# A change to a kernel

A Trainium2 kernel in raw Bass. Each change is traced through the code before it is run; then its result is given, and at the end why.

## The inputs

The reference program's inputs, by name, type and shape:

~~~text
x: float32 [4, 64, 128, 128]
L0_conv_w_qkv: float32 [128, 64]
L0_conv_gamma1: float32 [128]
L0_conv_beta1: float32 [128]
L0_conv_pos_relative: float32 [16, 255]
L0_conv_gate_qr: float32 [1]
L0_conv_gate_kr: float32 [1]
L0_conv_gate_v_pos: float32 [1]
L0_conv_gate_v: float32 [1]
L0_conv_gamma_att: float32 [24]
L0_conv_beta_att: float32 [24]
L0_conv_gamma_v: float32 [16]
L0_conv_beta_v: float32 [16]
L1_conv_weight: float32 [64, 64, 3, 3]
L1_conv_pg_weight: float32 [27, 64, 3, 3]
L1_conv_pg_bias: float32 [27]
L2_conv_weight_loc: float32 [64, 64, 3, 3]
L2_conv_weight_L: float32 [64, 64, 9, 9]
L2_conv_bias_loc: float32 [64]
L2_conv_bias_ro: float32 [64]
L2_conv_eps_w: float32 [64, 64, 9]
L2_conv_eps_b: float32 [64]
L3_conv_W1: float32 [64, 64]
L3_conv_b1: float32 [64]
L3_conv_W2: float32 [576, 64]
L3_conv_b2: float32 [576]
L3_conv_alpha: float32 []
~~~

## The kernel

This version passes the check below. Parts that the changes do not touch are left out, as marked.

~~~python
import concourse.bass as bass
from concourse import mybir
from contextlib import ExitStack
import numpy as np
F32 = mybir.dt.float32
BF16 = mybir.dt.bfloat16
I32 = mybir.dt.int32
ALU = mybir.AluOpType
ACT = mybir.ActivationFunctionType
AX = mybir.AxisListType
B, C, H, W = 4, 64, 128, 128
HW = H * W
# ... lines 13 to 15 left out
KK = 9
STEPS = 5
NSEQ = 8
# ... lines 19 to 24 left out
class Steps:
    def __init__(self, eng, sem, start=0):
        self.eng, self.sem, self.start, self.n = eng, sem, start, 0
    def add(self, ins):
        ins.then_inc(self.sem, 1)
        self.n += 1
    def wait(self):
        self.eng.wait_ge(self.sem, self.start + self.n)
    def run(self, ins):
        self.add(ins)
        self.wait()
class Env:
# ... lines 37 to 47 left out
    def settled(self, eng):
        eng.wait_ge(self.loaded, self.loads)
    def sb(self, name, shape, dt=F32):
        return self.ctx.enter_context(self.nc.sbuf_tensor(name, shape, dt))
def load_constants(env, const_dram):
    nc = env.nc
    loaded = env.loaded = env.ctx.enter_context(nc.semaphore("const_loaded"))
    env.loads = 16 * len(const_dram)
    with nc.Block() as block:
        @block.sync
        def _(sp):
            for dst, src in const_dram:
                sp.dma_start(dst, src).then_inc(loaded, 16)
            sp.wait_ge(loaded, 16 * len(const_dram))
def image_stats(env, x):
    nc = env.nc
    here, stated, link = env.sem("half_loaded0"), env.sem("half_stated"), env.sem("stats_chain")
    here1 = env.sem("half_loaded1")
    with (
        nc.sbuf_tensor("st_x", [128, 2, HALF * W], F32) as xs,
        nc.sbuf_tensor("st_s", [128, 16, 6], F32) as st,
        nc.Block() as block,
    ):
# ... lines 71 to 81 left out
        def _(dve):
            c = Steps(dve, link)
            for b in range(B):
# ... lines 85 to 89 left out
                c.wait()
def group_norm(env, layer):
    nc = env.nc
    moments, summed, var_ready, rooted, link = (env.sem(n) for n in ("gn_moments", "gn_summed", "gn_var", "gn_root", "gn_chain"))
    with (
        nc.sbuf_tensor(f"gn_t{layer}", [128, 4, B], F32) as t,
        nc.psum_tensor(f"gn_p{layer}", [128, 2 * B], F32) as ps,
        nc.Block() as block,
    ):
        mean, var = env.mv[:, :, 0], env.mv[:, :, 1]
        @block.vector
        def _(dve):
            c = Steps(dve, link)
# ... lines 103 to 111 left out
            c.run(nc.vector.reciprocal(env.gsc[:, :], t[:, 0, :]))
            c.run(nc.vector.scalar_tensor_tensor(out=env.gsh[:, :], in0=t[:, 1, :], scalar=-1.0, in1=env.gsc[:, :],
# ... lines 114 to 123 left out
def qkv_stats(env, x):
    nc = env.nc
    N = 2048
    ITER = B * HW // N
    PAIRS = HW // N // 2
    loaded = [env.sem("x_loaded0"), env.sem("x_loaded1")]
    normed, projected, rectified, stated, link, rooted = (
        env.sem(n) for n in ("x_normed", "qkv_projected", "qkv_rectified", "qkv_stated", "qkv_chain", "qkv_root"))
    kept = env.sem("stats_kept")
    with (
        nc.sbuf_tensor("qs_x", [64, 2, N], F32) as xs,
        nc.sbuf_tensor("qs_n", [64, 2, N], F32) as xn,
        nc.sbuf_tensor("qs_y", [128, 2, N], F32) as ys,
        nc.sbuf_tensor("qs_st", [128, ITER // 2, 48], F32) as st,
        nc.sbuf_tensor("qs_now", [128, 8, 6], F32) as now,
        nc.psum_tensor("qs_p", [128, 2, N], F32) as ps,
        nc.Block() as block,
    ):
        @block.sync
        def _(sp):
            with sp.Fori(0, B) as b, sp.Fori(0, PAIRS) as g:
                for s in range(2):
                    sp.wait_ge(normed, (b * PAIRS + g) * 2)
                    sp.dma_start(xs[:, s, :], x.rearrange("b c h w -> b c (h w)")[b, :, bass.ds(g * (2 * N) + s * N, N)]
                                 ).then_inc(loaded[s], 16)
        @block.scalar
        def _(act):
            with act.Fori(0, ITER // 2) as i:
                act.wait_ge(stated, i * 8)
                for s in range(2):
                    for q in range(4):
                        act.wait_ge(projected, i * 8 + 4 * s + q + 1)
# ... lines 156 to 158 left out
        def _(pe):
            with pe.Fori(0, ITER // 2) as i:
                for s in range(2):
                    pe.wait_ge(normed, i * 2 + s + 1)
                    pe.wait_ge(rectified, i * 8)
                    for q in range(4):
                        nc.tensor.matmul(ps[:, s, 512 * q:512 * q + 512], env.wqkv[:, :], xn[:, s, 512 * q:512 * q + 512],
                                         start=True, stop=True).then_inc(projected, 1)
        @block.vector
        def _(dve):
            with dve.Fori(0, B) as b, dve.Fori(0, PAIRS) as g:
                i = b * PAIRS + g
                for s in range(2):
                    dve.wait_ge(loaded[s], (i + 1) * 16)
                    dve.wait_ge(projected, i * 8)
                    nc.vector.tensor_scalar(xn[:, s, :], xs[:, s, :], env.gsc[0:64, bass.ds(b, 1)],
                                            env.gsh[0:64, bass.ds(b, 1)], ALU.mult, ALU.add).then_inc(normed, 1)
# ... lines 176 to 183 left out
            nc.vector.bn_aggr(env.tmp[:, 0:2], st[:, :, :].rearrange("p a b -> p (a b)")).then_inc(link, 1)
    eps_added = env.sem("bn1_eps")
    u = env.tmp
    with nc.Block() as block:
        @block.vector
        def _(dve):
            c = Steps(dve, link, 1)
# ... lines 191 to 200 left out
def attention_stats(env, x, posrev, v_dram):
    nc = env.nc
    NG = W // 4
    PER = NG // 2
    img = [env.sem("image_loaded0"), env.sem("image_loaded1")]
    pos_in, tables_made, tables_kept, bc_made, bc_kept, ones_set = (
        env.sem(n) for n in ("pos_loaded", "pos_grams", "pos_kept", "bc_made", "bc_kept", "ones_set"))
    staged, projected, evacuated, affine, grammed, used, v_scaled, v_stored, link, plink = (
        env.sem(n) for n in ("group_staged", "group_projected", "group_evacuated", "qk_affine", "grammed", "grams_used",
                             "v_affine", "v_stored", "grams_chain", "v_chain"))
    v_ready = env.sem("v_evacuated")
    v_stored1 = env.sem("v_stored1")
    with ExitStack() as m:
        sb = lambda n, s, d=F32: m.enter_context(nc.sbuf_tensor(n, s, d))
        xi = sb("as_x", [64, 2, H, W])
        xw = sb("as_w", [64, 2, 2, 4, 128])
        yt = sb("as_y", [128, 2, 2, 4, 66])
        vt = sb("as_v", [128, 2, 4 * HEADS, 9])
        pt = sb("as_pt", [128, 8, HEADS, 128])
        bq = sb("as_bq", [128, 2, 32, 33])
        s66, t66 = sb("as_s66", [128, 66]), sb("as_t66", [128, 66])
        sv, tv = sb("as_sv", [128, 64]), sb("as_tv", [128, 64])
# ... lines 223 to 233 stand in the diff
                sp.dma_start(pt[:, :, h, :], bass.AP(tensor=posrev.tensor, offset=0, ap=[[1, 128], [255, 8], [1, 128]])
                             ).then_inc(pos_in, 16)
            def load_image(b):
                sp.dma_start(xi[:, b % 2, :, :].rearrange("c h w -> c (h w)"), x[b].rearrange("c h w -> c (h w)")
                             ).then_inc(img[b % 2], 16)
            load_image(0)
            for b in range(B):
                if b + 1 < B:
                    if b >= 1:
                        sp.wait_ge(staged, b * PER * 4)
                    load_image(b + 1)
                with sp.Fori(0, PER) as i:
                    for s in range(2):
                        u = (b * PER + i) * 2 + s
                        sp.wait_ge(v_scaled, u + 1)
                        sp.dma_start(v_dram[b, bass.ds(i * 2 + s, 1), :, :].rearrange("o p f -> (o p) f"),
                                     vt[:, s, :, :].rearrange("p a c -> p (a c)")
                                     ).then_inc((v_stored, v_stored1)[s], 16)
            sp.wait_ge(v_stored, 16 * B * PER)
            sp.wait_ge(v_stored1, 16 * B * PER)
        @block.gpsimd
        def _(pool):
            c = Steps(pool, ones_set)
            c.add(nc.gpsimd.memset(vt[:, :, :, 8], 1.0))
            c.add(nc.gpsimd.memset(one[:, :], 1.0))
            c.add(nc.gpsimd.memset(yt[:, :, :, :, :].rearrange("p s k n f -> p (s k n) f")[:, :, 32:66:33], 1.0))
            c.add(nc.gpsimd.memset(acc[:, :, :], 0.0))
            pool.wait_ge(bc_kept, 1)
            with pool.Fori(0, B) as b, pool.Fori(0, PER) as i:
                for s in range(2):
                    u = (b * PER + i) * 2 + s
                    pool.wait_ge(v_ready, u + 1)
                    v = vt[:, s, :, 0:8].rearrange("p (n h) c -> p n h c", n=4)
                    bc = lambda t: t[:, :].rearrange("p (o h c) -> p o h c", o=1, c=8).broadcast_to([128, 4, 8, 8])
                    nc.gpsimd.tensor_tensor(v, v, bc(sv), ALU.mult).then_inc(plink, 1)
                    pool.wait_ge(plink, u + 1)
                    nc.gpsimd.tensor_tensor(v, v, bc(tv), ALU.add).then_inc(v_scaled, 1)
        @block.scalar
        def _(act):
            act.wait_ge(ones_set, 4)
            with act.Fori(0, B) as b:
                if True:
                    with act.Fori(0, PER) as i:
                        for s in range(2):
                            u = (b * PER + i) * 2 + s
# ... lines 279 to 285 stand in the diff
                                if k == 0:
                                    act.wait_ge((v_stored, v_stored1)[s], (b * PER + i) * 16)
                                    nc.scalar.activation(vt[:, s, :, 0:8].rearrange("p (n h) c -> p n h c", n=4),
                                                         src[:, :, 64:128].rearrange("p n (h c) -> p n h c", c=8),
                                                         ACT.Relu).then_inc(v_ready, 1)
        @block.tensor
        def _(pe):
            pe.wait_ge(pos_in, 16 * HEADS)
            pe.wait_ge(ones_set, 4)
            nc.tensor.matmul(pb[:, 0, 0:128], env.s1[:, 0:1].broadcast_to([128, 128]), env.ident[:, :], start=True, stop=True)
            nc.tensor.matmul(pb[:, 0, 128:256], env.t1[:, 0:1].broadcast_to([128, 128]), env.ident[:, :], start=True, stop=True
                             ).then_inc(bc_made, 1)
            for r in range(8):
                if r < 2:
                    pe.wait_ge(bc_kept, 1)
                else:
                    pe.wait_ge(tables_kept, r - 1)
                qk, a0 = r // 4, (r % 4) * 8
                for a in range(8):
                    for j in range(4):
                        p = 4 * (a0 + a) + j
                        w = pt[:, 4 * qk:4 * qk + 4, :, 127 - p].rearrange("p c h -> p (c h)")
                        nc.tensor.matmul(pb[32 * j:32 * j + 32, r % 2, 33 * a:33 * a + 32], w, w, start=True, stop=True,
                                         tile_position=(0, 32 * j))
# ... lines 310 to 335 stand in the diff
            dve.wait_ge(bc_made, 1)
            for src, a, b in ((0, s66, sv), (128, t66, tv)):
                c.add(nc.vector.memset(ones_cols(a[:, :]), 1.0 if src == 0 else 0.0))
                c.add(nc.vector.tensor_copy(a[:, :].rearrange("p (q f) -> p q f", q=2)[:, :, 0:32],
                                            pb[:, 0, src:src + 64].rearrange("p (q f) -> p q f", q=2)))
                c.add(nc.vector.tensor_copy(b[:, :], pb[:, 0, src + 64:src + 128]))
            c.wait()
            nc.vector.memset(env.tmp[:, 15:16], 0.0).then_inc(bc_kept, 1)
            for r in range(8):
                dve.wait_ge(tables_made, r + 1)
                qk, a0 = r // 4, (r % 4) * 8
                nc.vector.tensor_tensor(bq[:, qk, a0:a0 + 8, :], pb[:, r % 2, 0:264].rearrange("p (a f) -> p a f", a=8),
                                        env.same_head[:, :].rearrange("p (o f) -> p o f", o=1).broadcast_to([128, 8, 33]),
# ... lines 349 to 389 stand in the diff
            c.wait()
    attention_scales(env)
def attention_scales(env):
    nc = env.nc
    summed, var_ready, rooted, const_ready, const_made, link = (
        env.sem(n) for n in ("mom_summed", "att_var", "att_root", "att_const", "att_const_bc", "att_chain"))
    count = float(B * W * H * H)
    with ExitStack() as m:
        t = m.enter_context(nc.sbuf_tensor("sc_t", [128, 8, 3], F32))
        ps = m.enter_context(nc.psum_tensor("sc_p", [128, 512], F32))
        block = m.enter_context(nc.Block())
        @block.tensor
        def _(pe):
            nc.tensor.matmul(ps[:, 0:6], env.headsum[:, :], env.mom[:, :, :].rearrange("p a b -> p (a b)"),
                             start=True, stop=True).then_inc(summed, 1)
            pe.wait_ge(const_ready, 1)
            nc.tensor.matmul(ps[:, 16:24], env.tmp[0:8, 0:1].broadcast_to([8, 128]), env.ident[0:8, 0:8],
                             start=True, stop=True).then_inc(const_made, 1)
        @block.scalar
        def _(act):
            act.wait_ge(var_ready, 1)
            nc.scalar.activation(t[:, 4, :], t[:, 3, :], ACT.Sqrt).then_inc(rooted, 1)
        @block.vector
        def _(dve):
            c = Steps(dve, link)
# ... lines 415 to 421 left out
            c.wait()
# ... lines 423 to 441 left out
            c.wait()
            c.add(nc_.tensor_scalar(env.ab[:, 0:2], env.alpha[:, :], env.s1[0:64, 0:1], None, ALU.mult))
            c.add(nc_.tensor_scalar(env.ab[:, 2:4], env.alpha[:, :], env.t1[0:64, 0:1], None, ALU.mult))
            c.wait()
def split_qk(env, x, y1, y2):
    nc = env.nc
    N = 8 * H
    PER = W // 16
    img = [env.sem("image_loaded0"), env.sem("image_loaded1")]
    staged, projected, rectified, scaled, high, rest, middle, low = (
        env.sem(n) for n in ("sp_staged", "sp_projected", "sp_rectified", "sp_scaled", "sp_high", "sp_rest", "sp_middle", "sp_low"))
    stored = [env.sem("parts_stored0"), env.sem("parts_stored1")]
    with ExitStack() as m:
        sb = lambda n, s, d=F32: m.enter_context(nc.sbuf_tensor(n, s, d))
        xi = sb("sp_x", [64, 2, H, W])
        xw = sb("sp_w", [64, 2, N])
# ... lines 458 to 461 left out
        ps = m.enter_context(nc.psum_tensor("sp_ps", [128, 2, N], F32))
        block = m.enter_context(nc.Block())
        @block.sync
        def _(sp):
            def load_image(b):
                sp.dma_start(xi[:, b % 2, :, :].rearrange("c h w -> c (h w)"), x[b].rearrange("c h w -> c (h w)")
                             ).then_inc(img[b % 2], 16)
            load_image(0)
            for b in range(B):
                if b + 1 < B:
                    if b >= 1:
                        sp.wait_ge(staged, b * PER * 2)
                    load_image(b + 1)
                with sp.Fori(0, PER) as i:
                    for s in range(2):
                        u = (b * PER + i) * 2 + s
# ... lines 478 to 484 left out
            for s in range(2):
                sp.wait_ge(stored[s], 48 * B * PER)
        @block.vector
        def _(dve):
            with dve.Fori(0, 2) as bb:
                for par in range(2):
                    b = bb * 2 + par
                    with dve.Fori(0, PER) as i:
                        v = b * PER + i
                        for s in range(2):
                            dve.wait_ge(img[par], (bb + 1) * 16)
                            dve.wait_ge(projected, 2 * v)
                            nc.vector.tensor_scalar(xw[:, s, :].rearrange("c (w h) -> c w h", h=H),
                                                    xi[:, par, :, bass.ds((i * 2 + s) * 8, 8)].rearrange("c h w -> c w h"),
                                                    env.gsc[0:64, bass.ds(b, 1)], env.gsh[0:64, bass.ds(b, 1)],
                                                    ALU.mult, ALU.add).then_inc(staged, 1)
                        for s in range(2):
# ... lines 502 to 504 left out
                            for a in range(2):
                                from_z = z[:, s, :].rearrange("c (w h e) -> c e h w", w=8, e=2) if a else z[:, s, :]
                                nc.vector.tensor_scalar(val[:, s, a, :].rearrange("c (e h w) -> c e h w", w=8, e=2) if a else val[:, s, a, :],
                                                        from_z, env.ab[:, a:a + 1], env.ab[:, 2 + a:3 + a],
                                                        ALU.mult, ALU.add).then_inc(scaled, 1)
                        for s in range(2):
                            dve.wait_ge(scaled, 4 * v + 2 * s + 2)
# ... lines 512 to 516 left out
        def _(pe):
            with pe.Fori(0, B * PER) as v:
                for s in range(2):
                    pe.wait_ge(staged, 2 * v + s + 1)
                    pe.wait_ge(rectified, 2 * v)
                    for n in range(2):
                        last = nc.tensor.matmul(ps[:, s, 512 * n:512 * n + 512], env.wqkv[:, :],
                                                xw[:, s, 512 * n:512 * n + 512], start=True, stop=True)
                    last.then_inc(projected, 1)
        @block.scalar
        def _(act):
            with act.Fori(0, B * PER) as v:
                for s in range(2):
                    act.wait_ge(projected, 2 * v + s + 1)
                    act.wait_ge(scaled, 4 * v)
                    nc.scalar.activation(z[:, s, :], ps[0:64, s, :], ACT.Relu).then_inc(rectified, 1)
                for s in range(2):
                    act.wait_ge(scaled, 4 * v + 2 * s + 2)
# ... lines 535 to 540 left out
        def _(pool):
            with pool.Fori(0, B * PER) as v:
# ... lines 543 to 546 left out
def attention(env, posrev, picks, y1, y2, v_dram, av_d, den_d, vp_d):
    nc = env.nc
    N = NSEQ * H
# ... lines 550 to 562 left out
    GROUPS = ((0, 3), (24, 2), (40, 1))
    PLACES = [4 * (r % 4) + r // 4 for r in range(16)]
    with ExitStack() as m:
        sb = lambda n, s, d=F32: m.enter_context(nc.sbuf_tensor(n, s, d))
# ... lines 567 to 577 left out
        pb = sb("at_pb", [48, 3, 255], BF16)
# ... lines 579 to 584 left out
        pp = lambda n, w: m.enter_context(nc.psum_tensor(n, [128, w, 512], F32))
        pq, ptt, prr, pvv = pp("at_pq", 2), pp("at_pt", 2), pp("at_prr", 2), pp("at_pvv", 2)
        block = m.enter_context(nc.Block())
        rows = lambda y, t0, nt, r0, c: y[t0:t0 + nt, r0:r0 + c * HEADS, :]
        @block.sync
        def _(sp):
# ... lines 591 to 597 left out
            for r0, r1, t in ((0, 24, 0), (24, 40, 1), (40, 48, 2)):
                sp.dma_start(rel[r0:r1, :], pb[r0:r1, t, :]).then_inc(posd, 16)
                sp.dma_start(rel[48 + r0:48 + r1, 1:255], pb[r0:r1, t, 0:254]).then_inc(posd, 16)
# ... lines 601 to 620 left out
            def store(k, s):
                sp.wait_ge(av_out, 4 * k + 4)
                sp.wait_ge(vp_out, 4 * k + 4)
                for j in range(4):
                    src = o1[32 * j:32 * j + 9, s, :, :]
                    every4 = lambda d: d.rearrange("r (a f) p -> r a f p", f=4)[:, :, j, :]
                    sp.dma_start(every4(av_d[bass.ds(k, 1)].rearrange("o c h n p -> (o c) (h n) p")), src[0:8]
                                 ).then_inc(stored[s], 16)
                    sp.dma_start(every4(den_d[bass.ds(k, 1)].rearrange("o h n p -> o (h n) p")), src[8:9]
# ... lines 630 to 647 left out
            with sp.Fori(1, NBLK // 2 - 1) as v:
# ... lines 649 to 657 left out
        def _(pool):
            def place(u, e):
                pool.wait_ge(mt_out, u + 1)
                nc.gpsimd.tensor_tensor(md[:, e, :, :], mt[:, e, :].rearrange("p (o c) -> p o c", o=1).broadcast_to([64, 16, 32]),
                                        own[:, :].rearrange("p (r o) -> p r o", o=1).broadcast_to([64, 16, 32]), ALU.mult
# ... lines 663 to 668 left out
            with pool.Fori(0, 2 * NBLK - 1) as v:
# ... lines 670 to 672 left out
        def stream(eng, work, start, end):
            start()
            work(0, 0, True, False)
            with eng.Fori(0, NBLK // 2 - 1) as v:
# ... lines 677 to 681 left out
        def _(pe):
            def qk(k, s, q, ts):
                for t in ts:
                    n = 16 * k + 4 * q + t
                    if isinstance(n, int) and n < 2:
# ... lines 687 to 690 left out
                    for e in range(4):
                        nh = 16 * q + 4 * t + e
                        c = slice((nh % NSEQ) * H, (nh % NSEQ) * H + H)
                        last = nc.tensor.matmul(pq[:, t % 2, 128 * e:128 * e + 128], kb[96:120, s, nh // NSEQ, c],
                                                aq[96:120, s, nh // NSEQ, c], start=True, stop=True, tile_position=(96, 0))
                    last.then_inc(qk_done, 1)
            def arrivals(k, s, loads=LOADS):
                return 16 * loads * (k // 2 + 1) if isinstance(k, int) else (k - s) * (8 * loads) + 16 * loads
            def transposed_maxima(k, s, q):
                u = 4 * k + q
                pe.wait_ge(maxed, 4 * u + 4)
                if not (isinstance(u, int) and u < 1):
                    pe.wait_ge(subbed, 4 * u - 1)
                nc.tensor.matmul(ptt[0:64, q % 2, 0:128], mx[:, q % 2, :], env.ident[:, :], start=True, stop=True).then_inc(mt_done, 1)
            def spread(k, s, q, t):
                u = 4 * k + q
                pe.wait_ge(placed, u + 1)
                if not (isinstance(u, int) and u < 1 and t < 2):
# ... lines 709 to 711 left out
            def times_v(k, s, q, t):
                u = 4 * k + q
                if t == 0:
                    pe.wait_ge(v_arrived[s], 32 * (k // 2 + 1) if isinstance(k, int) else (k - s) * 16 + 32)
# ... lines 716 to 719 left out
                for j in range(4):
                    nh = 16 * q + 4 * t + j
                    at = ((nh % NSEQ) * HEADS + nh // NSEQ) * 9
                    last = nc.tensor.matmul(pvv[32 * j:32 * j + 9, 0, 128 * t:128 * t + 128], vt[:, s, at:at + 9],
                                            X[:, s, nh // 2, :, nh % 2], start=True, stop=True, tile_position=(0, 32 * j))
                if t == 3:
                    last.then_inc(av_done, 1)
            def times_vpos(k, s, f, half):
# ... lines 728 to 732 left out
                for i in range(4 * half, 4 * half + 4):
                    for j in range(4):
                        p = 32 * j + 8 * f + i
                        last = nc.tensor.matmul(pvv[32 * j:32 * j + 8, 1, 64 * i:64 * i + 64], pv[:, :, 127 - p],
                                                X[:, s, :, p, :], start=True, stop=True, tile_position=(0, 32 * j))
                if half == 1:
                    last.then_inc(vp_done, 1)
            def relative(k, s, r):
# ... lines 741 to 745 left out
                for i in range(4):
                    p = 8 * PLACES[r] + 2 * i
                    last = nc.tensor.matmul(prr[:, r % 2, 128 * i:128 * i + 128], rel[:, 127 - p:255 - p],
                                            a[0:96, s, :, :, p // 2, :].rearrange("c e h n -> c (e h) n"), start=True, stop=True)
                last.then_inc(rel_done, 1)
# ... lines 751 to 813 left out
        def _(dve):
            def work(k, s, first, final):
                for q in range(4):
                    prev = (k, s, q - 1) if q else (k - 1, 1 - s, 3)
                    for t in range(4):
# ... lines 819 to 822 left out
                        for i in range(2):
                            x2 = X[:, s, 8 * q + 2 * t + i, :, :]
                            last = nc.vector.scalar_tensor_tensor(
                                out=x2, in0=pq[:, t % 2, 256 * i:256 * i + 256].rearrange("p (e b) -> p b e", e=2),
                                scalar=env.hconst[:, h:h + 1], in1=x2, op0=ALU.add, op1=ALU.add)
                        last.then_inc(added, 1)
# ... lines 829 to 844 left out
            def combine(k, s, q):
                u = 4 * k + q
                dve.wait_ge(mt_done, u + 1)
                if not (isinstance(u, int) and u < 2):
                    dve.wait_ge(placed, u - 1)
                nc.vector.tensor_reduce(mt[:, q % 2, :], ptt[0:64, q % 2, 0:128].rearrange("p (g c) -> p c g", c=32),
                                        AX.X, ALU.max, negate=True).then_inc(mt_out, 1)
# ... lines 852 to 928 left out
def normalise_attention(env, av_d, den_d, vp_d, zav_d, zvp_d):
    nc = env.nc
    N = 2 * NSEQ * H
    PER = 4
    loaded = [env.sem("nz_loaded0"), env.sem("nz_loaded1")]
    stored = [env.sem("nz_stored0"), env.sem("nz_stored1")]
    den_in, turned, den_out = env.sem("sums_loaded"), env.sem("sums_inverted"), env.sem("sums_stored")
    av_ready, vp_ready, stated, kept, link = (
        env.sem(n) for n in ("nz_av", "nz_vp", "nz_stated", "nz_kept", "nz_chain"))
    summed, var_ready, rooted = env.sem("z_summed"), env.sem("z_var"), env.sem("z_root")
    with ExitStack() as m:
# ... lines 940 to 945 left out
        ps = m.enter_context(nc.psum_tensor("nz_ps", [128, 512], F32))
        block = m.enter_context(nc.Block())
        def load(eng, b, i, s):
            for half in range(2):
                for e in range(2):
                    k = b * 16 + half * 8 + i * 2 + e
                    dst = lambda d: d[64 * half:64 * half + 64, s, e * 1024:e * 1024 + 1024]
                    src = lambda d: d[bass.ds(k, 1)].rearrange("o c h n p -> (o h) c (n p)")
                    eng.dma_start(dst(av), src(av_d)).then_inc(loaded[s], 16)
                    eng.dma_start(dst(vp), src(vp_d)).then_inc(loaded[s], 16)
                    eng.dma_start(dst(den), den_d[bass.ds(k, 1)].rearrange("o h n p -> (o h) (n p)")
                                  .rearrange("h (c f) -> h c f", c=1).broadcast_to([HEADS, VD, NSEQ * H])).then_inc(loaded[s], 16)
# ... lines 958 to 970 left out
        def _(act):
# ... lines 972 to 980 left out
            for s in range(2):
                act.wait_ge(stored[s], 32 * B * PER // 2)
# ... lines 983 to 985 left out
        def _(pool):
            with pool.Fori(0, B * PER // 2) as v:
                for s in range(2):
                    pool.wait_ge(loaded[s], (v + 1) * 12 * 16)
                    nc.gpsimd.tensor_tensor(vp[:, s, :], vp[:, s, :], den[:, s, :], ALU.mult).then_inc(vp_ready, 1)
        @block.vector
        def _(dve):
            dve.wait_ge(den_in, 16)
            nc.vector.reciprocal(inv[:, :, :], inv[:, :, :]).then_inc(turned, 1)
            with dve.Fori(0, B * PER // 2) as v:
                for s in range(2):
                    u = 2 * v + s
                    dve.wait_ge(loaded[s], (v + 1) * 12 * 16)
# ... lines 999 to 1036 left out
def add_attention(env, x, zav_d, zvp_d, x1):
    nc = env.nc
    P = H // 2
    loaded = [env.sem("aa_loaded0"), env.sem("aa_loaded1")]
    stored = [env.sem("aa_stored0"), env.sem("aa_stored1")]
    scaled, mixed, summed, stated, aggregated, kept = (
        env.sem(n) for n in ("aa_scaled", "aa_mixed", "aa_summed", "aa_stated", "aa_aggr", "aa_kept"))
# ... lines 1044 to 1102 left out
def load_padded(sp, xp, x, b, sem, read=None):
    img = x[bass.ds(b, 1)].rearrange("o c h w -> (o c) h w")
# ... lines 1105 to 1118 left out
def convolve(nc, out, weights, xp, row, steps=None):
    for i in range(6):
        ky, kx = i // 3 * 2, i % 3
        last = nc.tensor.matmul(out, weights[:, i, :], xp[:, row + ky:row + ky + 4, kx:kx + W] if isinstance(row, int) else xp[:, bass.ds(row + ky, 4), kx:kx + W], start=(i == 0), stop=(i == 5))
    return last
def deformable(env, x1, pgw, dcw, table, x2, wst, bias, st, gsc2, gsh2, x3):
    nc = env.nc
    G = H // 4
    NP = G // 2
    x_in = [env.sem(f"xp_loaded{q}") for q in range(4)]
    wl, cleared, link, normed = (env.sem(n) for n in ("dcw_loaded", "borders_cleared", "dc_chain", "xp_normed"))
    xt_done, xt_out, t_stored, z_stored = (env.sem(n) for n in ("xt_done", "xt_out", "table_stored", "table_zeroed"))
    next_in, next_normed, piece_turned, piece_out = (
        env.sem(n) for n in ("next_rows_loaded", "next_rows_normed", "piece_turned", "piece_out"))
    conv_done, conv_out, prt_done, mask_out, idx_ready = (
        env.sem(n) for n in ("offsets_done", "offsets_out", "offsets_turned", "mask_out", "indices_ready"))
# ... lines 1135 to 1146 left out
        env.sem(n) for n in ("cv_rows_normed", "cv_done", "cv_out", "x3_stated", "x3_kept"))
    moments, summed, var_ready, rooted, gn_link, gn_ready = (
        env.sem(n) for n in ("x2_moments", "x2_summed", "x2_var", "x2_root", "x2_chain", "x2_scales"))
    edge = env.sem("cv_edge_rows_normed")
    with ExitStack() as m:
# ... lines 1152 to 1163 left out
        base0, base = sb("dc_base0", [128, 4, 2, KK]), sb("dc_base", [128, 4, 2, KK])
# ... lines 1165 to 1176 left out
        ps = m.enter_context(nc.psum_tensor("dc_ps", [128, 5, 512], F32))
# ... lines 1178 to 1180 left out
        def pairs(eng, b, params, consume, early=lambda b: None, late=lambda b: None):
# ... lines 1182 to 1201 left out
        def _(sp):
# ... lines 1203 to 1239 left out
            for b in range(B):
# ... lines 1241 to 1259 left out
                def consume(g, s, i):
# ... lines 1261 to 1269 left out
                    if more and s == 0:
                        last = isinstance(g, int) and g == G - 2
# ... lines 1272 to 1300 left out
        def _(act):
# ... lines 1302 to 1306 left out
            for b in range(B):
# ... lines 1308 to 1318 left out
                def consume(g, s, i):
                    n = b * G + g
                    if b:
# ... lines 1322 to 1324 left out
                        t = nc.scalar.activation(cvx[:, s, :, 1:W + 1], cvx[:, s, :, 1:W + 1], ACT.Identity, bias=gsh2[:, b - 1:b],
                                                 scale=gsc2[:, b - 1:b])
# ... lines 1327 to 1334 left out
                    if more and s == 0:
                        act.wait_ge(next_in, 32 * (b * NP + i + 1))
                        nc.scalar.activation(nxt[:, :, :], nxt[:, :, :], ACT.Identity, bias=env.gsh[:, b + 1:b + 2],
                                             scale=env.gsc[:, b + 1:b + 2]).then_inc(next_normed, 1)
# ... lines 1339 to 1527 left out
def bayes_weights(env, ins, wst, bias):
    nc = env.nc
    loaded, e_ready, e_done, l_done, link = (env.sem(n) for n in ("bw_loaded", "bw_abs", "bw_exp", "bw_ln", "bw_chain"))
    with (
        nc.sbuf_tensor("bw_L", [128, C, KK, KK], F32) as L,
        nc.sbuf_tensor("bw_loc", [128, C, KK], F32) as loc,
        nc.sbuf_tensor("bw_eps", [128, C, KK], F32) as eps,
        nc.sbuf_tensor("bw_low", [128, KK, KK], F32) as low,
        nc.sbuf_tensor("bw_d", [128, C * KK + 1], F32) as d,
        nc.sbuf_tensor("bw_e", [128, C * KK + 1], F32) as e,
        nc.sbuf_tensor("bw_s", [128, C, KK], F32) as acc,
        nc.Block() as block,
    ):
        N = C * KK
# ... lines 1542 to 1585 left out
def convolution(env, x2, x3, wst, bias, st, gsc2, gsh2):
    nc = env.nc
    G = H // 4
    b = B - 1
    x_in = [env.sem(f"cv_x_loaded{q}") for q in range(4)]
    normed, link, conv_done, o_out, stated, kept = (
        env.sem(n) for n in ("cv_x_normed", "cv_chain", "cv_done", "cv_out", "x3_stated", "x3_kept"))
# ... lines 1593 to 1668 left out
def dynamic_filters(env, ins, x3, out):
    nc = env.nc
    CH, GR, R = 4, 4, 8
    N = R // 2 * W
    BANKS, RING, LAG = 5, 15, 6
    GROUPS = [(b, step, g) for b in range(B) for step in range(STEPS) for g in range(GR)]
# ... lines 1675 to 1680 left out
    w_in, normed, link = (env.sem(n) for n in ("df_w_loaded", "df_normed", "df_chain"))
# ... lines 1682 to 1687 left out
    rooted, logged, seeded, checked, scaled, refined, moved, stepout, o_out = (env.sem(n) for n in (
# ... lines 1689 to 1691 left out
    with ExitStack() as m:
# ... lines 1693 to 1702 left out
        py = m.enter_context(nc.psum_tensor("df_py", [128, N], F32))
        pn = m.enter_context(nc.psum_tensor("df_pn", [128, N], F32))
# ... lines 1705 to 1716 left out
        def wait_update(eng, n):
            b, step, g = GROUPS[n // CH]
# ... lines 1719 to 1772 left out
        def _(pe):
            def hid(n):
                b, step, g = GROUPS[n // CH]
# ... lines 1776 to 1784 left out
            def tap(n, k):
# ... lines 1786 to 1790 left out
                if k < 6:
                    p = slice(64 * (k % 2), 64 * (k % 2) + 64)
                    nc.tensor.matmul(pk[:, j % BANKS, :], wp[p, k // 2, :], t[p, n % 2, :], start=True, stop=True,
                                     tile_position=(64 * (k % 2), 0)).then_inc(tapped, 1)
                else:
                    nc.tensor.matmul(pk[:, j % BANKS, :], ws[:, k - 6, :], t[:, n % 2, :], start=True, stop=True).then_inc(tapped, 1)
            def sums(n):
# ... lines 1798 to 1800 left out
                for k in range(6):
                    s = k % 2
                    nc.tensor.matmul(py[64 * s:64 * s + 64, :], pair[:, :], pr[:, (KK * n + k) % RING, :], start=(k < 2), stop=False,
                                     tile_position=(0, 64 * s))
                for s in range(2):
                    last = nc.tensor.matmul(py[64 * s:64 * s + 64, :], env.ident[:, 64 * s:64 * s + 64],
# ... lines 1807 to 1811 left out
                for s in range(2):
                    last = nc.tensor.matmul(pn[64 * s:64 * s + 64, :], pair[:, :], sq[:, (KK * n + s) % RING, :], start=True, stop=True,
                                            tile_position=(0, 64 * s))
# ... lines 1815 to 1828 left out
        def _(act):
# ... lines 1830 to 1869 left out
            for n in range(NC):
                q, c = n // CH, n % CH
                for k in range(KK):
# ... lines 1873 to 1881 left out
                    if q >= 2 and (c, k) == (3, 2):
                        b, step, g = GROUPS[q - 2]
# ... lines 1884 to 1890 left out
            def add(n, into, other, earlier=0):
                pool.wait_ge(squared, KK * n + other + 1)
                if earlier:
                    pool.wait_ge(nadded, 6 * n + earlier)
                a = sq[:, (KK * n + into) % RING, :]
                nc.gpsimd.tensor_tensor(a, a, sq[:, (KK * n + other) % RING, :], ALU.add).then_inc(nadded, 1)
# ... lines 1897 to 1900 left out
            def scale(n):
                q, i = n // CH, n % CH
                pool.wait_ge(seeded, 2 * q + i // 2 + 1)
                pool.wait_ge(yjoined, n + 1)
                y = yr[:, q % 2, i, :]
                nc.gpsimd.tensor_tensor(y, y, inv[:, i, :], ALU.mult).then_inc(scaled, 1)
# ... lines 1907 to 1993 left out
        env = Env(nc, ctx)
        env.vecs = env.sb("vecs", [128, NVEC])
        env.mv = env.sb("mv", [128, B, 2])
        env.gsc = env.sb("gsc", [128, B])
        env.gsh = env.sb("gsh", [128, B])
        env.gavg = env.sb("gavg", [128, 128])
        env.ident = env.sb("ident", [128, 128])
        env.headsum = env.sb("headsum", [128, 128])
        env.same_head = env.sb("same_head", [128, 33])
        env.wqkv = env.sb("wqkv", [64, O2])
        env.s1 = env.sb("s1", [128, 1])
        env.t1 = env.sb("t1", [128, 1])
        env.tmp = env.sb("tmp", [128, 16])
        env.mom = env.sb("mom", [128, 3, 2])
        env.hconst = env.sb("hconst", [128, HEADS])
        env.alpha = env.sb("alpha", [64, 2])
        env.ab = env.sb("ab", [64, 4])
        env.vavg = env.sb("vavg", [128, 128])
        env.zc = env.sb("zc", [128, 3])
        env.coef = env.sb("coef", [128, 3])
# ... lines 2014 to 2092 left out
    pg = np.zeros((128, 6, 32), np.float32)
# ... lines 2094 to 2132 left out
~~~

## The check

Each version is built for the chip and then run in the instruction-level simulator with its race detector on. The run must end, and the outputs must be finite and agree with the reference within bounds. A version can fail by a data race, a semaphore race, a deadlock, NaN or inf, wrong values, a read of memory that it has not written, or a refusal by the build. The simulator fills memory that was never written with NaN and refuses most reads of bytes that still belong to an earlier tile.

## Change 1, to the kernel above

~~~diff
--- before.py
+++ after.py
@@ -223,11 +223,24 @@
         acc = sb("as_acc", [128, 3, 33])
         tm = sb("as_tm", [128, 4, 33])
         one = sb("as_one", [128, 1])
-        py = m.enter_context(nc.psum_tensor("as_py", [128, 2, 512], F32))
+        py = m.enter_context(nc.psum_tensor("as_py", [128, 2, 2, 512], F32))
         pg = m.enter_context(nc.psum_tensor("as_pg", [128, 2, 512], F32))
         pb = m.enter_context(nc.psum_tensor("as_pb", [128, 2, 512], F32))
         block = m.enter_context(nc.Block())
         ones_cols = lambda t: t.rearrange("p (a b) -> p a b", b=33)[:, :, 32]
+        def units(eng, step):
+            for b in range(B):
+                for s in range(2):
+                    step(b, s, s)
+                with eng.Fori(1, PER - 1) as i:
+                    for s in range(2):
+                        step(b, 2 * i + s, s)
+                for s in range(2):
+                    step(b, NG - 2 + s, s)
+        def following(b, g):
+            return (b + 1, 0) if isinstance(g, int) and g == NG - 1 else (b, g + 1)
+        def preceding(b, g):
+            return (b - 1, NG - 1) if isinstance(g, int) and g == 0 else (b, g - 1)
         @block.sync
         def _(sp):
             for h in range(HEADS):
@@ -279,7 +292,7 @@
                             act.wait_ge(grammed, (b * PER + i) * 4)
                             for k in range(2):
                                 act.wait_ge(projected, (b * PER + i) * 4 + 2 * s + k + 1)
-                                src = py[:, k, :].rearrange("p (n f) -> p n f", n=4)
+                                src = py[:, s, k, :].rearrange("p (n f) -> p n f", n=4)
                                 dst = yt[:, s, k, :, :].rearrange("p n (q f) -> p n q f", q=2)[:, :, :, 0:32]
                                 nc.scalar.activation(dst, src[:, :, 0:64].rearrange("p n (q f) -> p n q f", q=2),
                                                      ACT.Relu).then_inc(evacuated, 1)
@@ -310,26 +323,35 @@
                         last = nc.tensor.matmul(pb[32 * j:32 * j + 32, r % 2, 33 * a + 32:33 * a + 33], w, one[:, :],
                                                 start=True, stop=True, tile_position=(0, 32 * j))
                 last.then_inc(tables_made, 1)
-            with pe.Fori(0, B * PER) as v:
-                for s in range(2):
-                    for k in range(2):
-                        pe.wait_ge(staged, v * 4 + 2 * s + k + 1)
-                        if k == 0:
-                            pe.wait_ge(v_ready, v * 2 + s)
-                            pe.wait_ge(evacuated, v * 4 + 2 * s)
-                        for n in range(4):
-                            last = nc.tensor.matmul(py[:, k, 128 * n:128 * n + 128], xw[:, s, k, n, :], env.wqkv[:, :],
-                                                    start=True, stop=True)
-                        last.then_inc(projected, 1)
-                    for k in range(2):
-                        pe.wait_ge(affine, v * 4 + 2 * s + k + 1)
-                        pe.wait_ge(used, v * 2 + s)
-                        for n in range(4):
-                            for q in range(2):
-                                y = yt[:, s, k, n, 33 * q:33 * q + 33]
-                                last = nc.tensor.matmul(pg[32 * n:32 * n + 32, k, 64 * q:64 * q + 33], y[:, 0:32], y,
-                                                        start=True, stop=True, tile_position=(0, 32 * n))
-                        last.then_inc(grammed, 1)
+            def project(b, g, s):
+                u = b * NG + g
+                for k in range(2):
+                    pe.wait_ge(staged, 2 * u + k + 1)
+                    if k == 0 and not (isinstance(u, int) and u < 2):
+                        pe.wait_ge(v_ready, u - 1)
+                        pe.wait_ge(evacuated, 2 * u - 2)
+                    for n in range(4):
+                        last = nc.tensor.matmul(py[:, s, k, 128 * n:128 * n + 128], xw[:, s, k, n, :], env.wqkv[:, :],
+                                                start=True, stop=True)
+                    last.then_inc(projected, 1)
+            def gram(b, g, s):
+                u = b * NG + g
+                for k in range(2):
+                    pe.wait_ge(affine, 2 * u + k + 1)
+                    if k == 0 and not (isinstance(u, int) and u < 2):
+                        pe.wait_ge(used, u - 1)
+                    for n in range(4):
+                        for q in range(2):
+                            y = yt[:, s, k, n, 33 * q:33 * q + 33]
+                            last = nc.tensor.matmul(pg[32 * n:32 * n + 32, k, 128 * s + 64 * q:128 * s + 64 * q + 33], y[:, 0:32], y,
+                                                    start=True, stop=True, tile_position=(0, 32 * n))
+                    last.then_inc(grammed, 1)
+            def step(b, g, s):
+                if not (isinstance(g, int) and b * NG + g == B * NG - 1):
+                    project(*following(b, g), 1 - s)
+                gram(b, g, s)
+            project(0, 0, 0)
+            units(pe, step)
         @block.vector
         def _(dve):
             c = Steps(dve, link)
@@ -349,41 +371,55 @@
                                         ALU.mult).then_inc(tables_kept, 1)
             dve.wait_ge(tables_kept, 8)
             dve.wait_ge(ones_set, 4)
-            base, PERU = c.n, 7
-            def unit(b, par, i, s, loaded):
-                    u = (b * PER + i) * 2 + s
-                    g = i * 2 + s
-                    c = Steps(dve, link, base + u * PERU)
-                    dve.wait_ge(img[par], loaded)
-                    dve.wait_ge(projected, (b * PER + i) * 4)
-                    sc = (env.gsc[0:64, bass.ds(b, 1)], env.gsh[0:64, bass.ds(b, 1)], ALU.mult, ALU.add)
-                    nc.vector.tensor_scalar(xw[:, s, 0, :, :], xi[:, par, :, bass.ds(g * 4, 4)].rearrange("c h w -> c w h"),
-                                            *sc).then_inc(staged, 1)
-                    nc.vector.tensor_scalar(xw[:, s, 1, :, :], xi[:, par, bass.ds(g * 4, 4), :], *sc).then_inc(staged, 1)
-                    for k in range(2):
-                        y = yt[:, s, k, :, :]
-                        bc = lambda t: t[:, :].rearrange("p (o f) -> p o f", o=1).broadcast_to([128, 4, 66])
-                        dve.wait_ge(evacuated, u * 2 + k + 1)
-                        c.run(nc.vector.tensor_tensor(y, y, bc(s66), ALU.mult))
-                        nc.vector.tensor_tensor(y, y, bc(t66), ALU.add).then_inc(affine, 1)
-                    dve.wait_ge(grammed, u * 2 + 1)
-                    c.run(nc.vector.tensor_tensor(tm[:, 0, :], pg[:, 0, 64:97], env.same_head[:, :], ALU.mult))
-                    c.run(nc.vector.tensor_tensor(tm[:, 1, :], pg[:, 0, 0:33], tm[:, 0, :], ALU.mult))
-                    c.add(nc.vector.tensor_tensor(acc[:, 0, :], acc[:, 0, :], tm[:, 1, :], ALU.add))
-                    dve.wait_ge(grammed, u * 2 + 2)
-                    for q in range(2):
-                        c.add(nc.vector.tensor_tensor(tm[:, 2 + q, :], pg[:, 1, 64 * q:64 * q + 33],
-                                                      bq[:, q, bass.ds(g, 1), :].rearrange("p a f -> p (a f)"), ALU.mult))
-                    c.wait()
-                    nc.vector.tensor_tensor(acc[:, 1:3, :], acc[:, 1:3, :], tm[:, 2:4, :], ALU.add).then_inc(used, 1)
-                    dve.wait_ge(used, u + 1)
-                    assert c.n == PERU, c.n
-            with dve.Fori(0, 2) as bb:
-                for par in range(2):
-                    with dve.Fori(0, PER) as i:
-                        for s in range(2):
-                            unit(bb * 2 + par, par, i, s, (bb + 1) * 16)
-            c = Steps(dve, link, base + 2 * B * PER * PERU)
+            base, AFFINE, COMBINE = c.n, 2, 5
+            def stage(b, g, s):
+                u = b * NG + g
+                if isinstance(g, int) and g == 0:
+                    dve.wait_ge(img[b % 2], 16 * (b // 2) + 16)
+                if not (isinstance(u, int) and u < 2):
+                    dve.wait_ge(projected, 2 * u - 2)
+                sc = (env.gsc[0:64, b:b + 1], env.gsh[0:64, b:b + 1], ALU.mult, ALU.add)
+                nc.vector.tensor_scalar(xw[:, s, 0, :, :], xi[:, b % 2, :, bass.ds(g * 4, 4)].rearrange("c h w -> c w h"),
+                                        *sc).then_inc(staged, 1)
+                nc.vector.tensor_scalar(xw[:, s, 1, :, :], xi[:, b % 2, bass.ds(g * 4, 4), :], *sc).then_inc(staged, 1)
+            def scale(b, g, s):
+                u = b * NG + g
+                c = Steps(dve, link, base + u * AFFINE + (max(u - 1, 0) if isinstance(u, int) else u - 1) * COMBINE)
+                bc = lambda t: t[:, :].rearrange("p (o f) -> p o f", o=1).broadcast_to([128, 4, 66])
+                for k in range(2):
+                    dve.wait_ge(evacuated, u * 2 + k + 1)
+                    c.add(nc.vector.tensor_tensor(yt[:, s, k, :, :], yt[:, s, k, :, :], bc(s66), ALU.mult))
+                c.wait()
+                for k in range(2):
+                    nc.vector.tensor_tensor(yt[:, s, k, :, :], yt[:, s, k, :, :], bc(t66), ALU.add).then_inc(affine, 1)
+            def combine(b, g, s):
+                u = b * NG + g
+                scaled = min(u + 2, B * NG) if isinstance(u, int) else u + 2
+                c = Steps(dve, link, base + scaled * AFFINE + u * COMBINE)
+                dve.wait_ge(grammed, u * 2 + 1)
+                if not (isinstance(u, int) and u < 1):
+                    dve.wait_ge(used, u)
+                c.add(nc.vector.tensor_tensor(tm[:, 0, :], pg[:, 0, 128 * s + 64:128 * s + 97], env.same_head[:, :], ALU.mult))
+                dve.wait_ge(grammed, u * 2 + 2)
+                for q in range(2):
+                    c.add(nc.vector.tensor_tensor(tm[:, 2 + q, :], pg[:, 1, 128 * s + 64 * q:128 * s + 64 * q + 33],
+                                                  bq[:, q, bass.ds(g, 1), :].rearrange("p a f -> p (a f)"), ALU.mult))
+                c.wait()
+                c.run(nc.vector.tensor_tensor(tm[:, 1, :], pg[:, 0, 128 * s:128 * s + 33], tm[:, 0, :], ALU.mult))
+                c.run(nc.vector.tensor_tensor(acc[:, 0, :], acc[:, 0, :], tm[:, 1, :], ALU.add))
+                nc.vector.tensor_tensor(acc[:, 1:3, :], acc[:, 1:3, :], tm[:, 2:4, :], ALU.add).then_inc(used, 1)
+                assert c.n == AFFINE + COMBINE - 2, c.n
+            def step(b, g, s):
+                if not (isinstance(g, int) and b * NG + g == B * NG - 1):
+                    stage(*following(b, g), 1 - s)
+                scale(b, g, s)
+                if not (isinstance(g, int) and b * NG + g == 0):
+                    combine(*preceding(b, g), 1 - s)
+            stage(0, 0, 0)
+            units(dve, step)
+            combine(B - 1, NG - 1, 1)
+            dve.wait_ge(used, B * NG)
+            c = Steps(dve, link, base + B * NG * (AFFINE + COMBINE))
             mm = env.mom
             c.add(nc.vector.tensor_copy(mm[:, :, 0], acc[:, :, 32]))
             c.add(nc.vector.tensor_reduce(mm[:, :, 1], acc[:, :, 0:32], AX.X, ALU.add))
~~~

### Trace

1. The diff, hunk by hunk.
- Hunk 1: `py` grows from [128, 2, 512] to [128, 2, 2, 512]. The helpers `units`, `following` and `preceding` are added.
- Hunk 2: ScalarE reads `py[:, s, k, :]`. Its waits are unchanged.
- Hunk 3: TensorE projects unit u+1 before the gram of unit u. The `v_ready`, `evacuated` and `used` waits are loosened by one unit. The `pg` columns move to `128 * s + 64 * q`, still inside bank k.
- Hunk 4: VectorE splits into `stage(u+1)`, `scale(u)` and `combine(u-1)`. The `link` bases are new, `pg` is read at `128 * s`, the `img` wait is made only at g = 0, and b becomes a Python int.

2. PSUM space. `py` takes 4 banks, `pg` 2 and `pb` 2, which is 8 banks and 16 KiB per partition, exactly the limit. The PSUM tensors of earlier functions sit in closed `with` blocks, and `attention_scales` is called after the ExitStack ends. It fits. Each gram output is 33 columns, ending at most at 128 + 64 + 33 = 225, which is below 512.

3. Indices. NG = 32 and PER = 16, so u runs 0..127. `units` gives g = 0, 1, then 2..29 from `Fori(1, 15)`, then 30, 31, with s = g % 2. `following` at g = 31 gives (b+1, 0) with slot 1 - 1 = 0. `preceding` at g = 0 gives (b-1, 31) with slot 1. Inside the loop g+1 spans 3..30 and g-1 spans 1..28, so `bass.ds(g * 4, 4)` and `bq[:, q, bass.ds(g, 1), :]` stay in range.

4. The `link` counts. VectorE order: stage0, stage1, scale0, stage2, scale1, combine0, stage3, scale2, combine1, and so on.
- Before scale(u): u scales and u-1 combines have run, matching `u * AFFINE + (u - 1) * COMBINE`.
- Before combine(u): u+2 scales have run, capped at 128.
- combine adds 1 + 2 + 1 + 1 = 5 increments, and the assert reads 2 + 5 - 2 = 5.
- The final base is 128 · 7, the same as the old `2 * B * PER * PERU`.

5. Deadlock? ScalarE waits `grammed >= (b * PER + i) * 4` for both s. For u = 2v that is the grams of units up to u-1.
- TensorE order: P0, P1, G0, P2, G1, P3, G2.
- P2 needs `staged >= 5`, `v_ready >= 1` and `evacuated >= 2`. stage2 needs `projected >= 2` and comes after scale0, which needs `evacuated >= 2`. All are met.
- G1 needs `affine >= 3` from scale1, which needs ScalarE unit 1, whose wait is `grammed >= 0`.
- ScalarE unit 2 needs `grammed >= 4`, that is G1. P3 needs `evacuated >= 4` from unit 1.
- G2 needs `used >= 1` from combine0, which precedes scale2 on VectorE.
- At the end, G127 needs `used >= 126` from combine125, and the trailing combine127 waits `grammed >= 256`.

No cycle appears.

6. `py`. P(u) writes slot s. The last reader is ScalarE unit u-2: two `evacuated` reads and one `v_ready` read. `evacuated >= 2u - 2` and `v_ready >= u - 1` cover all three. ScalarE may read slot 1-s meanwhile, which is banks 2(1-s) and 2(1-s)+1, distinct from the banks being written.

7. `xw` and `xi`. stage(u) overwrites slot s, read by P(u-2), and `projected >= 2u - 2` covers that. For `xi`, the wait at g = 0 for b = 2 is `img[0] >= 32`, as before. The sync engine loads image 2 after `staged >= 1 * 16 * 4 = 64`, which is all stages of image 0. stage32 needs image 1, which is issued before the store loop of b = 0. stage64 runs in step u = 63 and needs image 2, issued before the store loop of b = 1. That order holds.

8. `yt`, `tm`, `acc`. ScalarE unit u rewrites the slot read by G(u-2), and `grammed >= 4v` covers it for both s. `c.wait()` separates the multiply from the add in scale. combine(u) rewrites `tm` after `dve.wait_ge(used, u)` and after the `c.run` waits of combine(u-1). The `acc[:, 1:3]` add reads `tm[:, 2:4]` after `c.wait()`.

9. `pg` by address. G(u) writes columns 128s..128s+96 of banks k = 0, 1. combine(u-2) read those columns, and `used >= u - 1` means combines 0..u-2 are done. The bytes are ordered.

10. `pg` by bank. Can TensorE write a bank while VectorE reads it? The old line `pe.wait_ge(used, v * 2 + s)` held G(u) until combine(u-1) had ended. The new `pe.wait_ge(used, u - 1)` does not.
- For u = 1: G1 has no `used` wait. With k = 0 it starts at `affine >= 3`, posted by the first add of scale1, and writes `pg[32n:32n+32, 0, 128:161]` and `192:225`, which is bank 0 on all four quadrants.
- The next VectorE work after scale1 is combine0. Its wait `grammed >= 1` was met by G0. It reads `pg[:, 0, 64:97]`, then `pg[:, 1, 0:33]` and `64:97`, then `pg[:, 0, 0:33]`, on all 128 partitions.
- G1 with k = 1 starts at `affine >= 4` and writes bank 1 while those reads are issuing.
- `grammed >= 2` names G0 only, and `used` is posted at the end of combine0, which G1 never waits for. No semaphore separates the two in either direction.

The Trainium skill, PSUM — Partial Sum Buffer, states that a TensorE write and a VectorE read of one bank and quadrant collide even at disjoint columns, and that guarding must go by bank and quadrant rather than by address. Both slots share each 2 KiB bank, so this is a bank conflict.

11. Middle and last trips. G64 waits `used >= 63` and `affine >= 129`, while combine63 follows scale64 directly. The same pairing holds for G127 against combine126. The same `affine` increments release both sides, so the overlap is built into every unit from u = 1 on.

12. `start=True` on G(u) clears the written-bits of the whole bank but leaves the data. Every gram matmul is a single group with start and stop, so the other slot's values are not altered by the flags. `pb` use is unchanged by the diff.

13. Weighing. Space, indices, chain counts and the `py`, `xw`, `yt` orderings close on quoted waits. The open fault is the unordered TensorE write against the VectorE read in the `pg` banks, first met at G1 against combine0. The remaining uncertainty is how finely the detector treats disjoint columns of one bank, and whether 8 banks builds. The forecast is a data race in the form of a PSUM bank conflict.

Verdict before the run: it fails with a data race (chance of passing: 22 in 100).

### Result

The version failed with a data race.

~~~text
PsumBankConflict: PSUM bank conflict (core 0): PE WRITE(as_pg) and the earlier DVE READ(as_pg) both use PSUM bank 4, partitions 0-31, and nothing orders them: the earlier instruction is DVE instruction #288 and engine PE is only synchronized with DVE instructions through #286.
Prior Instruction I-2166 : DVE TensorTensor wait:S[grammed_32]>=1 out=[dt.float32@as_tm_set:[[132, 128], [1, 33]]] in=[dt.float32@as_pg_set+64:[[1024, 128], [1, 33]], dt.float32@same_head_set:[[33, 128], [1, 33]]] op=AluOpType.mult  update:S[grams_chain_36]++1
Current Instruction I-1273 :  PE Matmult wait:S[qk_affine_31]>=3 out=[dt.float32@as_pg_set+128:[[1024, 32], [1, 33]]] in=[dt.float32@as_y_set+528:[[1056, 128], [1, 33]], dt.float32@as_y_set+528:[[1056, 128], [1, 32]]] start_tensor_calc=True stop_tensor_calc=True tile_size=(128, 32) tile_position=(0, 0) 
~~~

## Trying a fix

Step 10 found it: PE Matmult I-1273, waiting `qk_affine` at 3, is G1 writing `as_pg` at +128; DVE #288 is combine0's read at +64. Both use bank 4, because k picks the bank and s only the columns. A repair must give each slot its own bank, and so hold combine's first read until both grams of its unit are done.

~~~diff
--- before.py
+++ after.py
@@ -344,5 +344,5 @@
                         for q in range(2):
                             y = yt[:, s, k, n, 33 * q:33 * q + 33]
-                            last = nc.tensor.matmul(pg[32 * n:32 * n + 32, k, 128 * s + 64 * q:128 * s + 64 * q + 33], y[:, 0:32], y,
+                            last = nc.tensor.matmul(pg[32 * n:32 * n + 32, s, 128 * k + 64 * q:128 * k + 64 * q + 33], y[:, 0:32], y,
                                                     start=True, stop=True, tile_position=(0, 32 * n))
                     last.then_inc(grammed, 1)
@@ -397,14 +397,13 @@
                 scaled = min(u + 2, B * NG) if isinstance(u, int) else u + 2
                 c = Steps(dve, link, base + scaled * AFFINE + u * COMBINE)
-                dve.wait_ge(grammed, u * 2 + 1)
+                dve.wait_ge(grammed, u * 2 + 2)
                 if not (isinstance(u, int) and u < 1):
                     dve.wait_ge(used, u)
-                c.add(nc.vector.tensor_tensor(tm[:, 0, :], pg[:, 0, 128 * s + 64:128 * s + 97], env.same_head[:, :], ALU.mult))
-                dve.wait_ge(grammed, u * 2 + 2)
+                c.add(nc.vector.tensor_tensor(tm[:, 0, :], pg[:, s, 64:97], env.same_head[:, :], ALU.mult))
                 for q in range(2):
-                    c.add(nc.vector.tensor_tensor(tm[:, 2 + q, :], pg[:, 1, 128 * s + 64 * q:128 * s + 64 * q + 33],
+                    c.add(nc.vector.tensor_tensor(tm[:, 2 + q, :], pg[:, s, 128 + 64 * q:128 + 64 * q + 33],
                                                   bq[:, q, bass.ds(g, 1), :].rearrange("p a f -> p (a f)"), ALU.mult))
                 c.wait()
-                c.run(nc.vector.tensor_tensor(tm[:, 1, :], pg[:, 0, 128 * s:128 * s + 33], tm[:, 0, :], ALU.mult))
+                c.run(nc.vector.tensor_tensor(tm[:, 1, :], pg[:, s, 0:33], tm[:, 0, :], ALU.mult))
                 c.run(nc.vector.tensor_tensor(acc[:, 0, :], acc[:, 0, :], tm[:, 1, :], ALU.add))
                 nc.vector.tensor_tensor(acc[:, 1:3, :], acc[:, 1:3, :], tm[:, 2:4, :], ALU.add).then_inc(used, 1)
~~~

G(u+1) now writes bank 1-s while combine(u) reads bank s. G(u+2) returns to bank s only after `used` reaches u+1, posted after combine(u)'s reads. The stronger `grammed` wait closes no cycle, since scale(u) has already posted both `affine` counts. Space and `link` counts stay the same, and the columns end at 225. The remaining risk is a later fault that this early stop hid. Chance of passing: 88 in 100.

The patched version passed the check.

The pass confirms the slot-per-bank layout: no conflict remains in the simulator, though the patched version was not run on a chip. It cures the fault and keeps the one-unit lead of the grams over `combine`. It gives up the overlap of `combine`'s first read with the k = 1 gram of its own unit, an order this layout needs. The try says that a repair must give each slot its own bank, which is too strong: waiting for `used` at u, from u = 1 on, would also mend it, but would give up that lead.

## Why change 1 failed

The rule comes from the Trainium skill, PSUM — Partial Sum Buffer: two engines on one bank and quadrant collide even at disjoint columns. A chip would raise `PSUM_COLLISION` and could return wrong reads whenever the two overlap. In the passing kernel `pe.wait_ge(used, v * 2 + s)` held each gram until the previous unit's reads were done.

The trace in hindsight. Step 10 decided it, and its pair is the one that the message reports. One phrase of step 11 is wrong: the `affine` increments release only TensorE, while `combine` follows the adds in VectorE's program order and waits for `grammed`, `used` and its own chain. The result settles both doubts of step 13: the detector works by bank and partition range, so disjoint columns conflict, and eight banks build. The overlap at k = 1 (step 10's bank 1) and the later trips of step 11 are not shown by the failing run; the patched version removes them by the slot index. Step 2's "closed `with` blocks" rested partly on left-out lines, and the build bore it out.

To carry over. When a change double-buffers a PSUM tensor and loosens the TensorE wait by one unit, check that the two slots lie in different 2 KiB banks or quadrants, or that another wait still orders the accesses; disjoint columns of one bank do not separate a matmul write from a VectorE or ScalarE access.
